# A change to a kernel

A Trainium2 kernel in Tile for eight cores. Each change is traced through the code before it is run; then its result is given, and at the end why.

## The inputs

From the reference program:

~~~python
kernel_name = 'mk_recurrent_d1_jaxref_r8_8102f9'
~~~

The reference program's inputs, by name, type and shape, before any split over the cores:

~~~text
L0_attn_x: bfloat16 [8, 1024, 128]
L0_attn_W_qk: bfloat16 [128, 1024]
L0_attn_b_qk: bfloat16 [1024]
L0_attn_W_v: bfloat16 [128, 512]
L0_attn_b_v: bfloat16 [512]
L0_attn_W_out: bfloat16 [512, 128]
L0_attn_b_out: bfloat16 [128]
L0_attn_ln_gamma: bfloat16 [128]
L0_attn_ln_beta: bfloat16 [128]
L0_ffn_Wg: bfloat16 [8, 128]
L0_ffn_W1: bfloat16 [8, 256, 128]
L0_ffn_b1: bfloat16 [8, 256]
L0_ffn_W2: bfloat16 [8, 256, 128]
L0_ffn_b2: bfloat16 [8, 256]
L0_ffn_W3: bfloat16 [8, 128, 256]
L0_ffn_b3: bfloat16 [8, 128]
~~~

## The kernel

This version passes the check below. Parts that the changes do not touch are left out, as marked.

~~~python
from concourse import mybir
import concourse.bass as bass
BF = mybir.dt.bfloat16
F32 = mybir.dt.float32
U32 = mybir.dt.uint32
I32 = mybir.dt.int32
AF = mybir.ActivationFunctionType
ALU = mybir.AluOpType
AX = mybir.AxisListType
P = 128
NT = 8
H = 8
NE = 8
CAP = 384
NSLOT = NE * CAP
EPS = 1e-5
SHIFT = 40.0
RS2 = 2 ** -0.5
BURST = 26
def input_shard_spec():
    return {"L0_attn_x": (("core_a", "core_b", "hbm"), None, None)}
def kernel(tc, ins, outs):
    body(tc, ins, outs)
def body(tc, ins, outs):
    nc = tc.nc
    out = outs[0]
    x = ins["L0_attn_x"]
    V, A, G, T, SP = nc.vector, nc.scalar, nc.gpsimd, nc.tensor, nc.sync
    with tc.sbuf_pool(name="c", bufs=1) as c, tc.sbuf_pool(name="w", bufs=2) as w, \
            tc.tile_pool(name="dr", bufs=1, space=bass.MemoryType.DRAM) as dr, \
            tc.psum_pool(name="ps_s", bufs=2) as ps_s, tc.psum_pool(name="ps_o", bufs=2) as ps_o, \
            tc.psum_pool(name="ps_m", bufs=2) as ps_m:
        y_t = {}
        def mt(shape, dt, name):
            while len(lag) >= (1 if y_t else 2):
                lag.pop(0)()
            return ps_m.tile(shape, dt, name=name, tag="m")
        bad = c.tile([1, 1], I32, name="bad")
        region = tc.manual_schedule()
        region.__enter__()
        x_sb = c.tile([P, NT, P], BF, name="x_sb")
        xv = x[0, :, :].rearrange("(p t) d -> p t d", p=P)
        SP.dma_start(out=x_sb[:, 0:4, :], in_=xv[:, 0:4, :])
        SP.dma_start(out=x_sb[:, 4:8, :], in_=xv[:, 4:8, :])
        wqk = c.tile([P, 1024], BF, name="wqk")
        SP.dma_start(out=wqk[:], in_=ins["L0_attn_W_qk"][:, :])
        wg_n = c.tile([NE, P], BF, name="wg_n")
        SP.dma_start(out=wg_n[:], in_=ins["L0_ffn_Wg"][:, :])
        bqk = c.tile([4, 256], BF, name="bqk")
        SP.dma_start(out=bqk[:], in_=ins["L0_attn_b_qk"][:].rearrange("(c f) -> c f", c=4))
        wv = c.tile([P, 512], BF, name="wv")
        SP.dma_start(out=wv[:], in_=ins["L0_attn_W_v"][:, :])
        A.preload_act_table(AF.Sqrt)
        ident = c.tile([P, P], BF, name="ident")
        G.memset(ident[:], 0.0)
        G.affine_select(out=ident[:], in_=ident[:], pattern=[[-1, P]], compare_op=ALU.not_equal,
                        fill=1.0, base=0, channel_multiplier=1)
        zer = c.tile([P, 3 * P], BF, name="zer")
        V.memset(zer[:], 0.0)
        epst = c.tile([P, 1], F32, name="epst")
        V.memset(epst[:], EPS)
        xg_d = dr.tile([NSLOT, P], BF, name="xg_d")
        eo_d = dr.tile([NSLOT, P], BF, name="eo_d")
        SP.dma_start(out=xg_d[:, :].rearrange("(p a r) h -> p a (r h)", p=P, a=8),
                     in_=zer[:].unsqueeze(1).to_broadcast([P, 8, 3 * P]))
        w1T = c.tile([P, 1, 2048], BF, name="w1T")
        w2T = c.tile([P, 1, 2048], BF, name="w2T")
        w3T = c.tile([P, 2, 1024], BF, name="w3T")
        SP.dma_start_transpose(out=w1T[:], in_=ins["L0_ffn_W1"][:, :, :].rearrange("e f h -> (e f) h"))
        SP.dma_start_transpose(out=w2T[:], in_=ins["L0_ffn_W2"][:, :, :].rearrange("e f h -> (e f) h"))
        b1n = c.tile([NE, 256], BF, name="b1n")
        SP.dma_start(out=b1n[:], in_=ins["L0_ffn_b1"][:, :])
        b2n = c.tile([NE, 256], BF, name="b2n")
        SP.dma_start(out=b2n[:], in_=ins["L0_ffn_b2"][:, :])
        wo = c.tile([P, 4, P], BF, name="wo")
        SP.dma_start(out=wo[:], in_=ins["L0_attn_W_out"][:, :].rearrange("(c p) h -> p c h", p=P))
        SP.dma_start_transpose(out=w3T[:], in_=ins["L0_ffn_W3"][:, :, :].rearrange("e h f -> (e h) f"))
        bvn = c.tile([4, P], BF, name="bvn")
        SP.dma_start(out=bvn[:], in_=ins["L0_attn_b_v"][:].rearrange("(c f) -> c f", c=4))
        bo = c.tile([1, P], BF, name="bo")
        SP.dma_start(out=bo[:], in_=ins["L0_attn_b_out"][:].rearrange("(o h) -> o h", o=1))
        bet = c.tile([P, P], BF, name="bet")
        SP.dma_start(out=bet[:], in_=ins["L0_attn_ln_beta"][:].rearrange("(o h) -> o h", o=1).broadcast_to([P, P]))
        b3b = c.tile([P, NE * P], BF, name="b3b")
        SP.dma_start(out=b3b[:], in_=ins["L0_ffn_b3"][:, :].rearrange("(o e) h -> o (e h)", o=1).broadcast_to([P, NE * P]))
        gam = c.tile([P, P], BF, name="gam")
        SP.dma_start(out=gam[:], in_=ins["L0_attn_ln_gamma"][:].rearrange("(o h) -> o h", o=1).broadcast_to([P, P]))
        iotaE = c.tile([P, 2, NT, NE], U32, name="iotaE")
        G.iota(iotaE[:], pattern=[[0, 2 * NT], [1, NE]], base=0, channel_multiplier=0)
        eC = c.tile([P, NT, NE], F32, name="eC")
        G.iota(eC[:], pattern=[[0, NT], [CAP, NE]], base=0, channel_multiplier=0, allow_small_or_imprecise_dtypes=True)
        onesP = c.tile([P, P], BF, name="onesP")
        G.memset(onesP[:], 1.0)
        lst = c.tile([P, P], BF, name="lst")
        G.affine_select(out=lst[:], in_=onesP[:], pattern=[[1, P]], compare_op=ALU.is_gt,
                        fill=0.0, base=0, channel_multiplier=-1)
        st = c.tile([P, NT, 3], F32, name="st")
        rstd = c.tile([P, NT], F32, name="rstd")
        xn = c.tile([P, NT, P], BF, name="xn")
        xnT = c.tile([P, NT * P], BF, name="xnT")
        xT = c.tile([P, NT * P], BF, name="xT")
        def stats(pr):
            V.bn_stats(out=st[:, 2 * pr:2 * pr + 2, :].rearrange("p a b -> p (a b)"),
                       in_=x_sb[:, 2 * pr:2 * pr + 2, :].rearrange("p t d -> p d t"))
        sd = c.tile([P, NT], F32, name="sd")
        def sdev(hf):
            sl = slice(4 * hf, 4 * hf + 4)
            A.activation(out=sd[:, sl], in_=st[:, sl, 2], func=AF.Sqrt, bias=epst[:], scale=1.0 / P)
        def recip(hf):
            sl = slice(4 * hf, 4 * hf + 4)
            V.reciprocal(out=rstd[:, sl], in_=sd[:, sl])
        units_on = []
        def warm(n, cols=384):
            ps = ps_o.tile([P, 1, 512], F32, name="o", tag="o") if units_on else ps_s.tile([P, 2, 512], F32, name="s", tag="s")
            for _ in range(n):
                T.matmul(ps[:, 0, 0:cols], zer[:, 0:P], zer[:, 0:cols], start=True, stop=True)
        def norm_x(eng, t):
            eng.tensor_scalar(out=xn[:, t, :], in0=x_sb[:, t, :], scalar1=st[:, t, 1:2], scalar2=rstd[:, t:t + 1],
                              op0=ALU.subtract, op1=ALU.mult)
        lag = []
        hold = [False]
        def evict_later(f):
            if hold[0]:
                lag.append(f)
            else:
                f()
        def flush():
            while lag:
                lag.pop(0)()
        def trans(dst, srcs, name, pool=None):
            n = len(srcs)
            tp = mt([P, 512], BF, name) if pool is None else pool.tile([P, 2048], BF, name="s", tag="s")
            for i, s in enumerate(srcs):
                T.transpose(tp[:, i * P:(i + 1) * P], s, ident[:])
            evict_later(lambda: V.tensor_copy(out=dst, in_=tp[:, 0:n * P]))
        qT = [c.tile([P, 1024], BF, name=f"qT{i}") for i in range(4)]
        kT = [c.tile([P, 1024], BF, name=f"kT{i}") for i in range(4)]
        vA = c.tile([P, NT, H, 65], BF, name="vA")
        wqk_v = wqk[:].rearrange("p (c f j) -> p c f j", c=4, j=2)
        bqf = c.tile([P, 2, 4], F32, name="bqf")
        def proj(i, j, hf, eng="v"):
            ps = mt([P, 512], F32, "pj")
            T.matmul(ps[:], wqk_v[:, i, :, j], xnT[:, hf * 512:(hf + 1) * 512], start=True, stop=True)
            dst = (qT if j == 0 else kT)[i][:, hf * 512:(hf + 1) * 512]
            evict_later(lambda: V.tensor_scalar(out=dst, in0=ps[:], scalar1=bqf[:, j, i:i + 1], scalar2=None, op0=ALU.add))
        def proj_v(t):
            ps = mt([P, 512], F32, "pv_")
            T.matmul(ps[:], xnT[:, t * P:(t + 1) * P], wv[:], start=True, stop=True)
            evict_later(lambda: V.tensor_copy(out=vA[:, t, :, 0:64], in_=ps[:].rearrange("p (h d) -> p h d", h=H)))
# ... lines 150 to 158 left out
        NU = len(units)
        s_tiles, p_tiles = {}, {}
        emitted = set()
        def S(u):
            emitted.add(u)
            i, t0, nt, kts, b, _ = units[u]
            Q = nt * P
            s = ps_s.tile([P, 2, 512], F32, name="s", tag="s")
            for k, kt in enumerate(kts):
                for a in range(2):
                    T.matmul(s[:, a, k * Q:(k + 1) * Q], kT[i][a * 64:(a + 1) * 64, kt * P:(kt + 1) * P],
                             qT[i][a * 64:(a + 1) * 64, t0 * P:(t0 + nt) * P], start=True, stop=True)
            s_tiles[u] = s
        def E(u):
            pt = w.tile([P, 2, 512], BF, name="pt", tag="pt", bufs=16)
            A.activation(out=pt[:], in_=s_tiles.pop(u)[:], func=AF.Exp, scale=0.125, bias=-SHIFT)
            p_tiles[u] = pt
        o_tiles = {}
        oT = [c.tile([P, 1024], BF, name=f"oT{i}") for i in range(4)]
        rcall = c.tile([P, 2, 4, NT], F32, name="rcall")
        def PV(*us):
            for a in range(2):
                for u in us:
                    i, t0, nt, kts, b, k0 = units[u]
                    Q = nt * P
                    one = nt <= 2
                    if b not in o_tiles:
                        o_tiles[b] = [ps_o.tile([P, 512], F32, name="o", tag="o") for _ in range(1 if one else 2)]
                    pt = p_tiles[u]
                    o = o_tiles[b][0 if one else a]
                    for k, kt in enumerate(kts):
                        for j in range(nt):
                            off = ((a * nt + j) if one else j) * 65
                            T.matmul(o[:, off:off + 65], pt[:, a, k * Q + j * P:k * Q + (j + 1) * P], vA[:, kt, 2 * i + a, :],
                                     start=(kt == 0 and j == 0 and (a == 0 or not one)), stop=(kt == NT - 1 and j == nt - 1 and (a == 1 or not one)))
            for u in us:
                p_tiles.pop(u)
        on_t = {}
        dma_blks = (0, 1, 2, 3)
        def onorm(b):
            for f in onorm_ops(b):
                f()
        def onorm_ops(b):
            ops = []
            i, t0, nt, _, _ = blks[b]
            on = w.tile([P, nt, 2, 64], BF, name="on", tag="on")
            ob = o_tiles.pop(b)
            na = 2 // len(ob)
            for n, o in enumerate(ob):
                ov = o[:, 0:na * nt * 65].rearrange("p (a j d) -> p a j d", a=na, j=nt)
                rc = rcall[:, n * na:(n + 1) * na, i, t0:t0 + nt]
                ops.append(lambda ov=ov, rc=rc: V.reciprocal(out=rc, in_=ov[:, :, :, 64]))
                ops.append(lambda n=n, ov=ov, rc=rc: V.tensor_tensor(
                    out=on[:, :, n * na:(n + 1) * na, :].rearrange("p j a d -> p a j d"), in0=ov[:, :, :, 0:64],
                    in1=rc.unsqueeze(3).to_broadcast([P, na, nt, 64]), op=ALU.mult))
            on_t[b] = on
            return ops
        def otrans(b, pool=None):
            i, t0, nt, _, _ = blks[b]
            on = on_t.pop(b)
            if b in dma_blks:
                for j in range(nt):
                    SP.dma_start_transpose(out=oT[i][:, (t0 + j) * P:(t0 + j + 1) * P].unsqueeze(1), in_=on[:, j, :, :].rearrange("p a d -> p (a d)"))
                return
            trans(oT[i][:, t0 * P:(t0 + nt) * P], [on[:, j, :, :].rearrange("p a d -> p (a d)") for j in range(nt)], "tpo", pool)
        wgT = c.tile([P, 2 * NE], BF, name="wgT")
        slot = c.tile([P, 2, NT], U32, name="slot")
        w12 = c.tile([P, 2, NT], F32, name="w12")
        gt = {}
        def g_wg(part):
            if part == 0:
                gt["sm"] = c.tile([NE, 1], F32, name="wgs")
                V.tensor_reduce(out=gt["sm"][:], in_=wg_n[:], op=ALU.add, axis=AX.X)
            elif part == 1:
                gt["nm"] = c.tile([NE, 1], F32, name="wgm")
                V.tensor_scalar(out=gt["nm"][:], in0=gt["sm"][:], scalar1=1.0 / P, scalar2=None, op0=ALU.mult)
            else:
                nm = gt["nm"]
                hl = c.tile([NE, 2, P], BF, name="wghl")
# ... lines 238 to 240 left out
        def biasT():
            tp = mt([P, 512], BF, "tpg")
            bv = bqk[:].rearrange("c (f j) -> c f j", j=2)
            for j in range(2):
                T.transpose(tp[:, 4 * j:4 * j + 4], bv[:, :, j], ident[0:4, 0:4])
            V.tensor_copy(out=bqf[:], in_=tp[:, 0:8].rearrange("p (j c) -> p j c", j=2))
        def g_wgT():
            tp = mt([P, 512], BF, "tpg")
            for j in range(2):
                T.transpose(tp[:, 8 * j:8 + 8 * j], gt["hl"][:, j, :], ident[0:8, 0:8])
            V.tensor_copy(out=wgT[:], in_=tp[:, 0:16])
        def g_logits():
            lp = mt([P, NT, NE], F32, "lp")
            for t in range(NT):
                for j in range(2):
                    T.matmul(lp[:, t, :], xT[:, t * P:(t + 1) * P], wgT[:, j * NE:(j + 1) * NE], start=(j == 0), stop=(j == 1))
            lg = c.tile([P, NT, NE], F32, name="lg")
            V.tensor_copy(out=lg[:], in_=lp[:])
            gt["lg"] = lg
        def g_top():
            m8 = c.tile([P, NT, 8], F32, name="m8")
            for t in range(NT):
                V.max(out=m8[:, t, :], in_=gt["lg"][:, t, :])
            gt["m8"] = m8
        def g_idx():
            i8 = c.tile([P, NT, 8], U32, name="i8")
            gt["i8"] = i8
            for t in range(NT):
                V.max_index(out=i8[:, t, :], in_max=gt["m8"][:, t, :], in_values=gt["lg"][:, t, :])
        def g_mask():
            mk = c.tile([P, 2, NT, NE], BF, name="mk")
            V.tensor_tensor(out=mk[:], in0=iotaE[:], op=ALU.is_equal,
                            in1=gt["i8"][:, :, 0:2].rearrange("p t k -> p k t").unsqueeze(3).to_broadcast([P, 2, NT, NE]))
            gt["mk"] = mk
        def g_sum():
            mk = gt["mk"]
            M = c.tile([P, NT, NE], BF, name="M")
            V.tensor_tensor(out=M[:], in0=mk[:, 0, :, :], in1=mk[:, 1, :, :], op=ALU.add)
            gt["M"] = M
        def g_pos():
            M = gt["M"]
            pp = mt([P, NT, NE], F32, "pp")
            T.matmul(pp[:, :, :], lst[:], M[:, :, :], start=True, stop=False)
            for dd in range(1, NT):
                T.matmul(pp[:, dd:NT, :], onesP[:], M[:, 0:NT - dd, :], start=False, stop=(dd == NT - 1))
            posC = c.tile([P, NT, NE], F32, name="posC")
            V.tensor_tensor(out=posC[:], in0=pp[:], in1=eC[:], op=ALU.add)
            gt["posC"] = posC
        def g_slot1():
            ms = c.tile([P, 2, NT, NE], F32, name="ms")
            V.tensor_tensor(out=ms[:], in0=gt["posC"][:].unsqueeze(1).to_broadcast([P, 2, NT, NE]), in1=gt["mk"][:], op=ALU.mult)
            gt["ms"] = ms
        def g_slot2():
            slf = c.tile([P, 2, NT], F32, name="slf")
            V.tensor_reduce(out=slf[:], in_=gt["ms"][:], op=ALU.add, axis=AX.X)
            V.tensor_copy(out=slot[:], in_=slf[:])
        def pop1():
            if lag:
                lag.pop(0)()
        scat = []
        def g_scatter():
            for t in range(NT):
                for k in range(2):
                    ins_ = G.indirect_dma_start(out=xg_d[:, :], out_offset=bass.IndirectOffsetOnAxis(ap=slot[:, k, t:t + 1], axis=0),
                                                in_=xn[:, t, :], in_offset=None, oob_is_err=False)
                    if scat:
                        tc.declare_no_dep(ins_.ins, group="scat", reason="scatters write disjoint rows")
                    ins_ = ins_.ins
                    tc.add_to_no_dep_group("scat", ins_)
                    scat.append(ins_)
        gd = c.tile([P, NT], F32, name="gd")
        gw = c.tile([P, NT], F32, name="gw")
        def g_w1():
            V.tensor_tensor(out=gd[:], in0=gt["m8"][:, :, 0], in1=gt["m8"][:, :, 1], op=ALU.subtract)
            V.tensor_tensor(out=gd[:], in0=gd[:], in1=rstd[:], op=ALU.mult)
        def g_w2():
            A.activation(out=gw[:], in_=gd[:], func=AF.Tanh, scale=0.5)
        okt = c.tile([P, 2], F32, name="okt")
        def check_counts():
            pm = w.tile([P, NT, NE], F32, name="pm")
            mx = w.tile([P, 1], F32, name="pmx")
            V.tensor_tensor(out=pm[:], in0=gt["posC"][:], in1=eC[:], op=ALU.subtract)
            V.tensor_tensor(out=pm[:], in0=pm[:], in1=gt["M"][:], op=ALU.mult)
            V.tensor_reduce(out=mx[:], in_=pm[:].rearrange("p t e -> p (t e)"), op=ALU.max, axis=AX.X)
            V.tensor_scalar(out=okt[:, 0:1], in0=mx[:], scalar1=CAP - 0.5, scalar2=None, op0=ALU.is_lt)
        okr = c.tile([P, 8 * NT], F32, name="okr")
        def check_sums(part):
            rc = rcall[:].rearrange("p a i t -> p (a i t)")
            if part == 0:
                V.tensor_scalar(out=okr[:], in0=rc, scalar1=1e25, scalar2=okt[:, 0:1], op0=ALU.is_le, op1=ALU.mult)
            elif part == 1:
                V.scalar_tensor_tensor(out=okr[:], in0=rc, scalar=1e-30, in1=okr[:], op0=ALU.is_ge, op1=ALU.mult)
            else:
                V.tensor_reduce(out=gt["r", 6][:, 2 * P:2 * P + 1], in_=okr[:], op=ALU.min, axis=AX.X)
        def g_weights():
            for k in range(2):
                V.tensor_scalar(out=w12[:, k, :], in0=gw[:], scalar1=0.5 - k, scalar2=0.5, op0=ALU.mult, op1=ALU.add)
        bT = c.tile([P, 2, 2, NE], F32, name="bT")
        cst = c.tile([P, P], BF, name="cst")
        G.memset(cst[:], 0.0)
        xgT = c.tile([P, NE, CAP], BF, name="xgT")
        sg, hTs = {}, {}
        def consts():
            tp = mt([P, 512], BF, "tpc")
            for k, bn in enumerate((b1n, b2n)):
                bv = bn[:].rearrange("e (c f) -> e f c", c=2)
                for cc in range(2):
                    o = (k * 2 + cc) * 8
                    T.transpose(tp[:, o:o + 8], bv[:, :, cc], ident[0:8, 0:8])
            T.transpose(tp[:, 32:36], bvn[:], ident[0:4, 0:4])
            V.tensor_copy(out=bT[:].rearrange("p k c e -> p (k c e)"), in_=tp[:, 0:32])
            bvb = c.tile([P, 4], BF, name="bvb")
            V.tensor_copy(out=bvb[:], in_=tp[:, 32:36])
            gt["bvb"] = bvb
        def consts2():
            cp = mt([1, P], F32, "cp")
            for i in range(4):
                T.matmul(cp[:], gt["bvb"][:, i:i + 1], wo[:, i, :], start=(i == 0), stop=(i == 3))
            V.tensor_tensor(out=cst[0:1, :], in0=cp[:], in1=bo[:], op=ALU.add)
        def xload():
            for q in range(4):
                ld = SP.dma_start_transpose(out=xgT[:, 2 * q:2 * q + 2, :].rearrange("p a b -> p (a b)").unsqueeze(1),
                                            in_=xg_d[2 * q * CAP:(2 * q + 2) * CAP, :])
                for si in scat:
                    tc.add_manual_dep(ld.ins, si.name,
                                      mybir.DependencyInfo(mybir.DependencyClass.Sync, mybir.DependencyReason.DATA), reason="all scattered rows")
        def silu(e):
            g = ps_s.tile([P, 2, 512], F32, name="s", tag="s")
            sg[e] = w.tile([P, 2, CAP], BF, name="sg", tag="sg", bufs=8)
            for fc in range(2):
                T.matmul(g[:, fc, 0:CAP], w1T[:, 0, (2 * e + fc) * P:(2 * e + fc + 1) * P], xgT[:, e, :], start=True, stop=True)
            for fc in range(2):
                A.activation(out=sg[e][:, fc, :], in_=g[:, fc, 0:CAP], func=AF.Silu, bias=bT[:, 0, fc, e:e + 1], scale=1.0)
        def vhalf(e, fc):
            if fc == 0:
                hTs[e] = w.tile([P, 2, CAP], BF, name="hT", tag="hT", bufs=8)
            v = mt([P, CAP], F32, "v")[:]
            n = 2 * e + fc
            T.matmul(v, w2T[:, 0, n * P:(n + 1) * P], xgT[:, e, :], start=True, stop=True)
            V.scalar_tensor_tensor(out=hTs[e][:, fc, :], in0=v, scalar=bT[:, 1, fc, e:e + 1], in1=sg[e][:, fc, :], op0=ALU.add, op1=ALU.mult)
        def eout(e):
            flush()
            eo = mt([P, 3, P], F32, "eo")
            for j in range(3):
                for fc in range(2):
                    T.matmul(eo[:, j, :], hTs[e][:, fc, j * P:(j + 1) * P], w3T[:, fc, e * P:(e + 1) * P], start=(fc == 0), stop=(fc == 1))
            eos = w.tile([P, 3, P], BF, name="eos", tag="eos", bufs=3)
            V.tensor_tensor(out=eos[:], in0=eo[:], in1=b3b[:, e * P:(e + 1) * P].unsqueeze(1).to_broadcast([P, 3, P]), op=ALU.add)
            SP.dma_start(out=eo_d[e * CAP:(e + 1) * CAP, :].rearrange("(j p) h -> p j h", p=P), in_=eos[:])
        G2 = c.tile([P, NT, P], F32, name="G2")
        U2 = c.tile([P, NT, P], F32, name="U2")
        bx = c.tile([P, NT, P], F32, name="bx")
        eg = c.tile([P, NT, 2, P], BF, name="eg")
        mo = c.tile([P, NT, P], F32, name="mo")
        def gather():
            for t in range(NT):
                for k in range(2):
                    G.indirect_dma_start(out=eg[:, t, k, :], out_offset=None, in_=eo_d[:, :],
                                         in_offset=bass.IndirectOffsetOnAxis(ap=slot[:, k, t:t + 1], axis=0), oob_is_err=False)
        def comb_ops(t):
            return [lambda: V.tensor_scalar(out=mo[:, t, :], in0=eg[:, t, 0, :], scalar1=w12[:, 0, t:t + 1], scalar2=None, op0=ALU.mult),
                    lambda: V.scalar_tensor_tensor(out=mo[:, t, :], in0=eg[:, t, 1, :], scalar=w12[:, 1, t:t + 1], in1=mo[:, t, :],
                                                   op0=ALU.mult, op1=ALU.add)]
        def comb(t):
            for f in comb_ops(t):
                f()
        def weave(a, b):
            while a or b:
                if a:
                    a.pop(0)()
                if b:
                    b.pop(0)()
        gamc = c.tile([P, P], F32, name="gamc")
        gth = c.tile([P, NT, P], F32, name="gth")
        gz = c.tile([P, NT, P], F32, name="gz")
        def z0(t0, nt):
            sl = slice(t0, t0 + nt)
            A.activation(out=gth[:, sl, :], in_=mo[:, sl, :], func=AF.Tanh, scale=0.5)
        def z2(t0, nt):
            sl = slice(t0, t0 + nt)
            V.scalar_tensor_tensor(out=gz[:, sl, :], in0=gth[:, sl, :], scalar=1.0, in1=mo[:, sl, :], op0=ALU.add, op1=ALU.mult)
        def z3(t0, nt, eng):
            sl = slice(t0, t0 + nt)
            eng.tensor_tensor(out=U2[:, sl, :], in0=gz[:, sl, :], in1=bx[:, sl, :], op=ALU.mult)
        def z4(t0, nt, eng):
            sl = slice(t0, t0 + nt)
            eng.tensor_tensor(out=G2[:, sl, :], in0=gz[:, sl, :], in1=gamc[:].unsqueeze(1).to_broadcast([P, nt, P]), op=ALU.mult)
        def z5(t0, nt, eng):
            sl = slice(t0, t0 + nt)
            eng.tensor_tensor(out=U2[:, sl, :], in0=U2[:, sl, :], in1=x_sb[:, sl, :], op=ALU.add)
        def ymm(t0, nt, j, pairs=range(4)):
            if t0 not in y_t:
                y_t[t0] = mt([P, nt, P], F32, "y")
            y = y_t[t0]
            sl = slice((t0 + j) * P, (t0 + j + 1) * P)
            if 0 in pairs:
                T.matmul(y[:, j, :], onesP[:], cst[:], start=(j == 0), stop=False)
            for i in pairs:
                T.matmul(y[:, j, :], oT[i][:, sl], wo[:, i, :], start=False, stop=(i == 3 and j == nt - 1))
        def ostat(t0, nt):
            y = y_t[t0]
            if ("o", t0) not in gt:
                gt["o", t0] = (c.tile([P, nt, 3], F32, name=f"st2_{t0}"), c.tile([P, nt], F32, name=f"rs2_{t0}"))
            st2, rs2 = gt["o", t0]
            if nt == 1:
                s6 = c.tile([P, 6], F32, name=f"s6_{t0}")
                V.bn_stats(out=s6[:], in_=y[:, 0, :])
                V.bn_aggr(out=st2[:, 0, 1:3], in_=s6[:])
            else:
                for j in range(0, nt, 2):
                    V.bn_stats(out=st2[:, j:j + 2, :].rearrange("p a b -> p (a b)"), in_=y[:, j:j + 2, :].rearrange("p t d -> p d t"))
        def newton_ops(t0, nt, eng):
            st2, y = gt["o", t0]
            if ("nw", t0) not in gt:
                gt["nw", t0] = (c.tile([P, nt], F32, name=f"ve2_{t0}"), c.tile([P, nt], F32, name=f"nwa_{t0}"))
            v, a = gt["nw", t0]
            ops = [lambda: eng.tensor_scalar(out=v[:], in0=st2[:, :, 2], scalar1=1.0 / P, scalar2=EPS, op0=ALU.mult, op1=ALU.add),
                   lambda: eng.tensor_scalar(out=y[:].bitcast(I32), in0=v[:].bitcast(I32), scalar1=-0.5, scalar2=1597463007.0,
                                             op0=ALU.mult, op1=ALU.add)]
            for _ in range(2):
                ops += [lambda: eng.tensor_tensor(out=a[:], in0=y[:], in1=y[:], op=ALU.mult),
                        lambda: eng.scalar_tensor_tensor(out=a[:], in0=a[:], scalar=-0.5, in1=v[:], op0=ALU.mult, op1=ALU.mult),
                        lambda: eng.scalar_tensor_tensor(out=y[:], in0=a[:], scalar=1.5, in1=y[:], op0=ALU.add, op1=ALU.mult)]
            return ops
        def onewton(t0, nt, eng):
            weave(newton_ops(t0, nt, eng), [])
        def osqrt(t0):
            st2, rs2 = gt["o", t0]
            A.activation(out=rs2[:], in_=st2[:, :, 2], func=AF.Sqrt, bias=epst[:], scale=1.0 / P)
        def orecip(t0):
            rs2 = gt["o", t0][1]
            V.reciprocal(out=rs2[:], in_=rs2[:])
        tmps = {}
        SENDS = [0, 2, 4, 6]
        def make_res():
            for t0 in SENDS:
                pad = 2 if t0 == 6 else 0
                gt["r", t0] = c.tile([P, 2 * P + pad], BF, name=f"res{t0}")
                gt["e", t0] = c.tile([P, 8, 2 * P + pad], BF, name=f"every{t0}")
            G.memset(gt["r", 6][:, 2 * P:], 0.0)
        def otmp(t0, j):
            if (t0, j) not in tmps:
                tmps[t0, j] = tmp = w.tile([P, P], F32, name="tmp", tag="tmp", bufs=4)
                V.scalar_tensor_tensor(out=tmp[:], in0=y_t[t0][:, j, :], scalar=gt["o", t0][0][:, j, 1:2], in1=G2[:, t0 + j, :], op0=ALU.subtract, op1=ALU.mult)
        def ofin(t0, nt, j):
            st2, rs2 = gt["o", t0]
            res, col = gt["r", t0 + j - j % 2], (j % 2) * P
            otmp(t0, j)
            tmp = tmps.pop((t0, j))
            V.scalar_tensor_tensor(out=res[:, col:col + P], in0=tmp[:], scalar=rs2[:, j:j + 1], in1=U2[:, t0 + j, :], op0=ALU.mult, op1=ALU.add)
            if j == nt - 1:
                y_t.pop(t0)
        def collective():
            return tc.collective(replica_groups=[list(range(8))], shared_outs=[gt["e", t0][:] for t0 in SENDS], sems=len(SENDS))
        def osend(cc, t0):
            every, recv = gt["e", t0], cc.sems[t0 // 2]
            gt["inc", t0] = cc.remote_dma_broadcast_einops(every[:], gt["r", t0][:], remote_sem=recv, repeat="R p f -> S p R f")
        def oarrive(cc, t0):
            cc.wait_inc(cc.sems[t0 // 2], gt["inc", t0], acquire=[gt["e", t0][:]])
        def ostore(t0):
            SP.dma_start(out=out[:, :, :].rearrange("r (p t) h -> p r (t h)", p=P)[:, :, t0 * P:(t0 + 2) * P], in_=gt["e", t0][:, :, 0:2 * P])
        outblk = [(0, 4), (4, 2), (6, 2)]
        def slow():
            for t in range(NT):
                for i in range(4):
                    on = w.tile([P, 2, 64], BF, name="fon", tag="fon")
                    for a in range(2):
                        r = slice(a * 64, (a + 1) * 64)
                        s = ps_s.tile([P, 2, 512], F32, name="s", tag="s")
                        for k in range(2):
                            T.matmul(s[:, k, :], qT[i][r, t * P:(t + 1) * P], kT[i][r, k * 512:(k + 1) * 512], start=True, stop=True)
                        nb = w.tile([P, 1], F32, name="fnb", tag="fnb")
                        V.tensor_reduce(out=nb[:], in_=s[:].rearrange("p a b -> p (a b)"), op=ALU.max, axis=AX.X)
                        V.tensor_scalar(out=nb[:], in0=nb[:], scalar1=-0.125, scalar2=None, op0=ALU.mult)
                        pe = w.tile([P, 2, 512], BF, name="pt", tag="pt", bufs=16)
                        A.activation(out=pe[:], in_=s[:], func=AF.Exp, scale=0.125, bias=nb[:])
                        tp = ps_o.tile([P, 1024], BF, name="o", tag="o")
                        for k in range(NT):
                            T.transpose(tp[:, k * P:(k + 1) * P], pe[:].rearrange("p a b -> p (a b)")[:, k * P:(k + 1) * P], ident[:])
                        pT = w.tile([P, 2, 512], BF, name="pt", tag="pt", bufs=16)
# ... lines 521 to 525 left out
                        rc = w.tile([P, 1], F32, name="frc", tag="frc")
# ... lines 527 to 536 left out
            for e in range(NE):
                for hf in range(2):
                    sl = slice(hf * 512, (hf + 1) * 512)
                    g = ps_s.tile([P, 2, 512], F32, name="s", tag="s")
                    ge = w.tile([P, 2, 512], BF, name="pt", tag="pt", bufs=16)
                    h = w.tile([P, 2, 512], BF, name="pt", tag="pt", bufs=16)
# ... lines 543 to 549 left out
                    for j in range(4):
# ... lines 551 to 554 left out
                        tm = w.tile([P, P], F32, name="ftm", tag="ftm")
# ... lines 556 to 575 left out
        def fast():
# ... lines 577 to 579 left out
            raw = [ps_o.tile([P, 1024], BF, name="o", tag="o") for _ in range(2)]
# ... lines 581 to 584 left out
            sdev(0)
            A.activation(out=xT[:, 0:512], in_=raw[0][:, 0:512], func=AF.Copy)
            warm(3, 256)
            for t in range(4, 8):
# ... lines 589 to 600 left out
            norm_x(G, 6)
            tpn = mt([P, 512], BF, "tpn")
            for t in range(4):
                T.transpose(tpn[:, t * P:(t + 1) * P], xns[t], ident[:])
# ... lines 605 to 609 left out
            kq = [ps_s.tile([P, 2, 512], F32, name="s", tag="s") for _ in range(2)]
            T.matmul(kq[0][:, 0, 0:P], wqk_v[:, 0, :, 1], xnT[:, 0:P], start=True, stop=True)
            q0 = mt([P, 512], F32, "pj")
            T.matmul(q0[:, 0:256], wqk_v[:, 0, :, 0], xnT[:, 0:256], start=True, stop=True)
            T.matmul(kq[1][:, 0, 0:256], wqk_v[:, 0, :, 0], xnT[:, 256:512], start=True, stop=True)
            A.activation(out=kT[0][:, 0:P], in_=kq[0][:, 0, 0:P], func=AF.Identity, bias=bqf[:, 1, 0:1], scale=1.0)
            A.activation(out=qT[0][:, 256:512], in_=kq[1][:, 0, 0:256], func=AF.Identity, bias=bqf[:, 0, 0:1], scale=1.0)
            V.tensor_scalar(out=qT[0][:, 0:256], in0=q0[:, 0:256], scalar1=bqf[:, 0, 0:1], scalar2=None, op0=ALU.add)
            A.activation(out=xT[:, 512:1024], in_=raw[1][:, 0:512], func=AF.Copy)
            kr = mt([P, 384], F32, "pj")
            T.matmul(kr[:], wqk_v[:, 0, :, 1], xnT[:, P:512], start=True, stop=True)
            V.tensor_scalar(out=kT[0][:, P:512], in0=kr[:], scalar1=bqf[:, 1, 0:1], scalar2=None, op0=ALU.add)
            S(0)
            tpn = mt([P, 512], BF, "tpn")
            for t in range(4, 8):
                T.transpose(tpn[:, (t - 4) * P:(t - 3) * P], xns[t], ident[:])
# ... lines 626 to 629 left out
            F = {}
            units_on.append(1)
            def at(u, *fs):
                F.setdefault(u, []).extend(fs)
            at(0, lambda: proj(0, 1, 1), lambda: S(2), g_wgT, lambda: warm(2, 256))
            at(1, g_logits, lambda: warm(3, 256))
# ... lines 636 to 643 left out
            at(14, g_w1, consts)
            at(16, g_w2)
            at(17, lambda: proj(1, 1, 1))
            at(19, g_weights)
            at(20, xload)
            at(21, lambda: proj(1, 0, 1))
            def burst():
                vs = [(e, fc) for e in range(NE) for fc in range(2)]
                def some(n):
                    for _ in range(n):
                        vhalf(*vs.pop(0))
                for e in range(NE):
                    silu(e)
                    if e == NE - 1:
                        S(BURST + 1)
                    some([0, 2, 2, 1, 2, 2, 1, 2][e])
                S(BURST + 2)
                for u in (22, 23):
                    PV(u)
                    some(1)
                return [lambda: (some(1), eout(0)), lambda: (some(1), eout(1))] + [lambda e=e: eout(e) for e in range(2, NE)]
            at(23, lambda: proj(2, 1, 0))
            at(25, lambda: proj(2, 0, 0))
            at(22, lambda: proj(2, 1, 1))
            at(36, lambda: proj(3, 1, 0))
            at(37, lambda: proj(3, 0, 0))
            at(15, consts2)
            at(41, lambda: proj(3, 1, 1))
            at(43, lambda: proj(2, 0, 1))
            at(44, lambda: proj(3, 0, 1))
            at(19, check_counts)
            at(30, lambda: G.tensor_tensor(out=bx[:], in0=xn[:], in1=bet[:].unsqueeze(1).to_broadcast([P, NT, P]), op=ALU.add),
               lambda: G.tensor_scalar(out=bx[:], in0=bx[:], scalar1=0.5 * RS2, scalar2=None, op0=ALU.mult),
               lambda: G.tensor_scalar(out=gamc[:], in0=gam[:], scalar1=0.5 * RS2, scalar2=None, op0=ALU.mult))
            at(35, gather)
            for t in range(4):
                at(43 + t, lambda t=t: comb(t))
            at(49, lambda: comb(4))
            at(50, lambda: comb(5))
            at(48, lambda: z0(0, 4))
            at(49, lambda: z2(0, 4))
            at(50, lambda: [f(0, 4, G) for f in (z3, z5)])
            at(52, lambda: ostat(0, 4), lambda: weave(newton_ops(0, 4, V), onorm_ops(6) + [lambda: z4(0, 2, V), lambda: z4(2, 2, V)] + comb_ops(6) + comb_ops(7)))
            at(53, lambda: z0(4, 2))
            at(56, lambda: z0(6, 2))
            pvs = {}
            for b, (i, t0, nt, u0, n) in enumerate(blks):
                for k in range(n):
                    if b < 6:
                        s_ = [[6, 7, 8, 9, 10, 11, 12, 13], [16, 16, 17, 18, 18, 19, 20, 20],
                              [22, 22, 23, 24, 24, 25, BURST, BURST], [35, 35, 36, 36, 37, 37, 38, 38],
                              [40, 40, 41, 41, 42, 42, 43, 43], [45, 45, 46, 46, 47, 47, 48, 48]][b][k]
                    elif b == len(blks) - 1:
                        s_ = u0 + k + 1
                    else:
                        s_ = u0 + k + 1
                    s_ = max(s_, u0 + k + 1)
                    if s_ != BURST:
                        pvs.setdefault(s_, []).append(u0 + k)
                last = s_
                if b < len(blks) - 1:
                    at(last + (1 if b == 0 else 7 if b == 2 else 0), lambda b=b: b in (6, 7, 8) or onorm(b))
                    at(last + {1: 1, 2: 9, 3: 1, 7: 1, 8: 99}.get(b, 2), lambda b=b: otrans(b))
            for j in range(4):
                at(47 + j, lambda j=j: ymm(0, 4, j, range(3)))
                at(51, lambda j=j: ymm(0, 4, j, range(3, 4)))
            cx = []
            at(40, make_res)
            def enter():
                gt["cx"] = collective()
                cx.append(gt["cx"].__enter__())
            for j in (0, 2):
                at(53 + 3 * (j // 2), lambda j=j: [f(*g) for f, g in ((otmp, (0, j)), (otmp, (0, j + 1)), (ofin, (0, 4, j)), (ofin, (0, 4, j + 1)))])
            at(53, enter)
            for j in range(2):
                at(63, lambda j=j: ymm(6, 2, j, range(2)))
            at(54, lambda: osend(cx[0], 0))
            at(56, lambda: osend(cx[0], 2))
            at(56, lambda: z2(4, 2), lambda: [f(4, 2, G) for f in (z3, z4, z5)])
            for pairs in (range(3), range(3, 4)):
                for j in range(2):
                    at(58, lambda j=j, pairs=pairs: ymm(4, 2, j, pairs))
            at(58, lambda: oarrive(cx[0], 0), lambda: ostore(0), lambda: oarrive(cx[0], 2), lambda: ostore(2))
            at(58, lambda: ostat(4, 2), lambda: z2(6, 2), lambda: [f(6, 2, G) for f in (z3, z4, z5)])
            at(60, lambda: weave(newton_ops(4, 2, V), [lambda: None] * 2 + onorm_ops(8)), lambda: otmp(4, 0), lambda: otmp(4, 1),
               lambda: ofin(4, 2, 0), lambda: ofin(4, 2, 1), lambda: osend(cx[0], 4))
            first = {b[3] + b[4]: [lambda n=n: onorm(n)] for n, b in enumerate(blks) if n == 7}
            first.update({u: [lambda u=u: S(u + 2)] for u in [58]})
            ahead = {u: [lambda u=u: S(u + 2)] for u in [*range(1, 10), *range(27, 35)]}
            seq = []
            for u in range(NU):
                if u + 1 < NU and u + 1 not in emitted and u != BURST:
                    S(u + 1)
                E(u)
                for f in ahead.get(u, []):
                    f()
                PV(*pvs.get(u, []))
                hold[0] = u < 58
                flush()
                for f in first.get(u, []) + F.get(u, []):
                    f()
                if u == BURST:
                    flush()
                    hold[0] = False
                    seq = burst()
                elif seq:
                    seq.pop(0)()
            A.preload_act_table(AF.Sqrt)
            PV(*pvs.get(NU, []))
            hold[0] = True
            otrans(8)
            onorm(len(blks) - 1)
            flush()
            check_sums(0)
            otrans(len(blks) - 1, ps_s)
            for j in range(2):
                ymm(6, 2, j, range(2, 3))
            flush()
            hold[0] = False
            check_sums(1)
            check_sums(2)
            for j in range(2):
                ymm(6, 2, j, range(3, 4))
            ostat(6, 2)
            osqrt(6)
            otmp(6, 0)
            otmp(6, 1)
            orecip(6)
            ofin(6, 2, 0)
            ofin(6, 2, 1)
            osend(cx[0], 6)
            oarrive(cx[0], 4)
            oarrive(cx[0], 6)
            gt["cx"].__exit__(None, None, None)
            ostore(4)
            ostore(6)
            okm = c.tile([P, 1], BF, name="okm")
            V.tensor_reduce(out=okm[:], in_=gt["e", 6][:, :, 2 * P], op=ALU.min, axis=AX.X)
            fp = mt([1, 1], F32, "fp")
            T.matmul(fp[:], okm[:], onesP[:, 0:1], start=True, stop=True)
            V.tensor_scalar(out=bad[:], in0=fp[:], scalar1=P - 0.5, scalar2=None, op0=ALU.is_lt)
        fast()
        region.__exit__(None, None, None)
        flag = nc.values_load(bad[0:1, 0:1], min_val=0, max_val=1)
        with tc.If(flag != 0):
            slow()
~~~

## The check

Each version is built for the chip and then run in the instruction-level simulator with its race detector on. The run must end, and the outputs must be finite and agree with the reference within bounds. A version can fail by a data race, a semaphore race, a deadlock, NaN or inf, wrong values, a read of memory that it has not written, or a refusal by the build. The simulator fills memory that was never written with NaN and refuses most reads of bytes that still belong to an earlier tile. Tile gives a tile its slot at its first write; tiles of one tag take their slots in the order in which the code first writes them, while other ready work may be reordered; a deadlock over slots is found when the kernel is built.

## Change 1, to the kernel above

~~~diff
--- before.py
+++ after.py
@@ -16,7 +16,7 @@
 EPS = 1e-5
 SHIFT = 40.0
 RS2 = 2 ** -0.5
-BURST = 26
+E0 = 27
 def input_shard_spec():
     return {"L0_attn_x": (("core_a", "core_b", "hbm"), None, None)}
 def kernel(tc, ins, outs):
@@ -339,7 +339,7 @@
         cst = c.tile([P, P], BF, name="cst")
         G.memset(cst[:], 0.0)
         xgT = c.tile([P, NE, CAP], BF, name="xgT")
-        sg, hTs = {}, {}
+        hTs = {}
         def consts():
             tp = mt([P, 512], BF, "tpc")
             for k, bn in enumerate((b1n, b2n)):
@@ -364,29 +364,39 @@
                 for si in scat:
                     tc.add_manual_dep(ld.ins, si.name,
                                       mybir.DependencyInfo(mybir.DependencyClass.Sync, mybir.DependencyReason.DATA), reason="all scattered rows")
-        def silu(e):
-            g = ps_s.tile([P, 2, 512], F32, name="s", tag="s")
-            sg[e] = w.tile([P, 2, CAP], BF, name="sg", tag="sg", bufs=8)
-            for fc in range(2):
-                T.matmul(g[:, fc, 0:CAP], w1T[:, 0, (2 * e + fc) * P:(2 * e + fc + 1) * P], xgT[:, e, :], start=True, stop=True)
-            for fc in range(2):
-                A.activation(out=sg[e][:, fc, :], in_=g[:, fc, 0:CAP], func=AF.Silu, bias=bT[:, 0, fc, e:e + 1], scale=1.0)
+        gbs, ths, gvs = {}, {}, {}
+        def ghalf(e, fc):
+            if fc == 0:
+                gbs[e] = w.tile([P, 2, CAP], BF, name="gb", tag="gb", bufs=3)
+            gp = mt([P, CAP], F32, "g")
+            T.matmul(gp[:], w1T[:, 0, (2 * e + fc) * P:(2 * e + fc + 1) * P], xgT[:, e, :], start=True, stop=True)
+            dst = gbs[e][:, fc, :]
+            evict_later(lambda: V.tensor_scalar(out=dst, in0=gp[:], scalar1=bT[:, 0, fc, e:e + 1], scalar2=None, op0=ALU.add))
+        def gtanh(e):
+            ths[e] = w.tile([P, 2, CAP], F32, name="th", tag="th", bufs=3)
+            A.activation(out=ths[e][:], in_=gbs[e][:], func=AF.Tanh, scale=0.5)
         def vhalf(e, fc):
             if fc == 0:
-                hTs[e] = w.tile([P, 2, CAP], BF, name="hT", tag="hT", bufs=8)
-            v = mt([P, CAP], F32, "v")[:]
+                gvs[e] = w.tile([P, 2, CAP], BF, name="gv", tag="gv", bufs=3)
+            v = mt([P, CAP], F32, "v")
             n = 2 * e + fc
-            T.matmul(v, w2T[:, 0, n * P:(n + 1) * P], xgT[:, e, :], start=True, stop=True)
-            V.scalar_tensor_tensor(out=hTs[e][:, fc, :], in0=v, scalar=bT[:, 1, fc, e:e + 1], in1=sg[e][:, fc, :], op0=ALU.add, op1=ALU.mult)
+            T.matmul(v[:], w2T[:, 0, n * P:(n + 1) * P], xgT[:, e, :], start=True, stop=True)
+            dst, src = gvs[e][:, fc, :], gbs[e][:, fc, :]
+            evict_later(lambda: V.scalar_tensor_tensor(out=dst, in0=v[:], scalar=bT[:, 1, fc, e:e + 1], in1=src, op0=ALU.add, op1=ALU.mult))
+        def hmul(e, eng):
+            hTs[e] = w.tile([P, 2, CAP], BF, name="hT", tag="hT", bufs=4)
+            eng.scalar_tensor_tensor(out=hTs[e][:], in0=ths[e][:], scalar=1.0, in1=gvs[e][:], op0=ALU.add, op1=ALU.mult)
         def eout(e):
-            flush()
             eo = mt([P, 3, P], F32, "eo")
             for j in range(3):
                 for fc in range(2):
                     T.matmul(eo[:, j, :], hTs[e][:, fc, j * P:(j + 1) * P], w3T[:, fc, e * P:(e + 1) * P], start=(fc == 0), stop=(fc == 1))
-            eos = w.tile([P, 3, P], BF, name="eos", tag="eos", bufs=3)
-            V.tensor_tensor(out=eos[:], in0=eo[:], in1=b3b[:, e * P:(e + 1) * P].unsqueeze(1).to_broadcast([P, 3, P]), op=ALU.add)
-            SP.dma_start(out=eo_d[e * CAP:(e + 1) * CAP, :].rearrange("(j p) h -> p j h", p=P), in_=eos[:])
+            def ev():
+                eos = w.tile([P, 3, P], BF, name="eos", tag="eos", bufs=3)
+                V.scalar_tensor_tensor(out=eos[:], in0=eo[:], scalar=0.5, in1=b3b[:, e * P:(e + 1) * P].unsqueeze(1).to_broadcast([P, 3, P]),
+                                       op0=ALU.mult, op1=ALU.add)
+                SP.dma_start(out=eo_d[e * CAP:(e + 1) * CAP, :].rearrange("(j p) h -> p j h", p=P), in_=eos[:])
+            evict_later(ev)
         G2 = c.tile([P, NT, P], F32, name="G2")
         U2 = c.tile([P, NT, P], F32, name="U2")
         bx = c.tile([P, NT, P], F32, name="bx")
@@ -647,21 +657,12 @@
             at(19, g_weights)
             at(20, xload)
             at(21, lambda: proj(1, 0, 1))
-            def burst():
-                vs = [(e, fc) for e in range(NE) for fc in range(2)]
-                def some(n):
-                    for _ in range(n):
-                        vhalf(*vs.pop(0))
-                for e in range(NE):
-                    silu(e)
-                    if e == NE - 1:
-                        S(BURST + 1)
-                    some([0, 2, 2, 1, 2, 2, 1, 2][e])
-                S(BURST + 2)
-                for u in (22, 23):
-                    PV(u)
-                    some(1)
-                return [lambda: (some(1), eout(0)), lambda: (some(1), eout(1))] + [lambda e=e: eout(e) for e in range(2, NE)]
+            for e in range(NE):
+                at(E0 + 2 * e, lambda e=e: ghalf(e, 0), lambda e=e: ghalf(e, 1))
+                at(E0 + 2 * e + 1, lambda e=e: vhalf(e, 0), lambda e=e: vhalf(e, 1), lambda e=e: gtanh(e))
+                at(E0 + 2 * e + 2, lambda e=e: hmul(e, G))
+                at(E0 + 2 * e + 4, lambda e=e: eout(e))
+            at(E0 + 19, gather)
             at(23, lambda: proj(2, 1, 0))
             at(25, lambda: proj(2, 0, 0))
             at(22, lambda: proj(2, 1, 1))
@@ -672,67 +673,61 @@
             at(43, lambda: proj(2, 0, 1))
             at(44, lambda: proj(3, 0, 1))
             at(19, check_counts)
-            at(30, lambda: G.tensor_tensor(out=bx[:], in0=xn[:], in1=bet[:].unsqueeze(1).to_broadcast([P, NT, P]), op=ALU.add),
-               lambda: G.tensor_scalar(out=bx[:], in0=bx[:], scalar1=0.5 * RS2, scalar2=None, op0=ALU.mult),
+            at(2, lambda: G.tensor_tensor(out=bx[:], in0=xn[:], in1=bet[:].unsqueeze(1).to_broadcast([P, NT, P]), op=ALU.add),
+               lambda: G.tensor_scalar(out=bx[:], in0=bx[:], scalar1=0.5 * RS2, scalar2=None, op0=ALU.mult))
+            at(26,
                lambda: G.tensor_scalar(out=gamc[:], in0=gam[:], scalar1=0.5 * RS2, scalar2=None, op0=ALU.mult))
-            at(35, gather)
             for t in range(4):
-                at(43 + t, lambda t=t: comb(t))
-            at(49, lambda: comb(4))
-            at(50, lambda: comb(5))
-            at(48, lambda: z0(0, 4))
-            at(49, lambda: z2(0, 4))
-            at(50, lambda: [f(0, 4, G) for f in (z3, z5)])
-            at(52, lambda: ostat(0, 4), lambda: weave(newton_ops(0, 4, V), onorm_ops(6) + [lambda: z4(0, 2, V), lambda: z4(2, 2, V)] + comb_ops(6) + comb_ops(7)))
-            at(53, lambda: z0(4, 2))
-            at(56, lambda: z0(6, 2))
+                at([52, 54, 56, 57][t], lambda t=t: comb(t))
+            at(52, lambda: onorm(6))
+            at(58, lambda: z0(0, 4), lambda: z2(0, 4), lambda: [f(0, 4, V) for f in (z3, z5)])
+            at(59, lambda: ostat(0, 4), lambda: weave(newton_ops(0, 4, V), [lambda: z4(0, 2, V), lambda: z4(2, 2, V)]))
+            at(60, lambda: comb(4))
+            at(61, lambda: comb(5), lambda: z0(4, 2), lambda: z2(4, 2), lambda: [f(4, 2, V) for f in (z3, z4, z5)])
             pvs = {}
             for b, (i, t0, nt, u0, n) in enumerate(blks):
                 for k in range(n):
                     if b < 6:
                         s_ = [[6, 7, 8, 9, 10, 11, 12, 13], [16, 16, 17, 18, 18, 19, 20, 20],
-                              [22, 22, 23, 24, 24, 25, BURST, BURST], [35, 35, 36, 36, 37, 37, 38, 38],
-                              [40, 40, 41, 41, 42, 42, 43, 43], [45, 45, 46, 46, 47, 47, 48, 48]][b][k]
+                              [22, 22, 23, 24, 24, 25, 26, 26], [31, 32, 33, 34, 35, 36, 37, 38],
+                              [39, 40, 40, 41, 42, 43, 43, 44], [45, 45, 46, 46, 47, 47, 48, 48]][b][k]
                     elif b == len(blks) - 1:
                         s_ = u0 + k + 1
                     else:
                         s_ = u0 + k + 1
                     s_ = max(s_, u0 + k + 1)
-                    if s_ != BURST:
-                        pvs.setdefault(s_, []).append(u0 + k)
+                    pvs.setdefault(s_, []).append(u0 + k)
                 last = s_
                 if b < len(blks) - 1:
-                    at(last + (1 if b == 0 else 7 if b == 2 else 0), lambda b=b: b in (6, 7, 8) or onorm(b))
-                    at(last + {1: 1, 2: 9, 3: 1, 7: 1, 8: 99}.get(b, 2), lambda b=b: otrans(b))
+                    at(last + (1 if b == 0 else 0 if b == 2 else 0), lambda b=b: b in (6, 7, 8) or onorm(b))
+                    at(last + {1: 1, 2: 3, 3: 1, 7: 1, 8: 99}.get(b, 2), lambda b=b: otrans(b))
             for j in range(4):
-                at(47 + j, lambda j=j: ymm(0, 4, j, range(3)))
-                at(51, lambda j=j: ymm(0, 4, j, range(3, 4)))
+                at(53 + j, lambda j=j: ymm(0, 4, j, range(3)))
+                at(57, lambda j=j: ymm(0, 4, j, range(3, 4)))
             cx = []
             at(40, make_res)
             def enter():
                 gt["cx"] = collective()
                 cx.append(gt["cx"].__enter__())
+            at(60, enter)
             for j in (0, 2):
-                at(53 + 3 * (j // 2), lambda j=j: [f(*g) for f, g in ((otmp, (0, j)), (otmp, (0, j + 1)), (ofin, (0, 4, j)), (ofin, (0, 4, j + 1)))])
-            at(53, enter)
+                at(60 + j // 2, lambda j=j: [f(*g) for f, g in ((otmp, (0, j)), (otmp, (0, j + 1)), (ofin, (0, 4, j)), (ofin, (0, 4, j + 1)))],
+                   lambda j=j: osend(cx[0], j))
+            for pairs in (range(3), range(3, 4)):
+                for j in range(2):
+                    at(62, lambda j=j, pairs=pairs: ymm(4, 2, j, pairs))
+            at(62, lambda: oarrive(cx[0], 0), lambda: ostore(0), lambda: oarrive(cx[0], 2), lambda: ostore(2))
+            at(62, lambda: ostat(4, 2))
+            at(63, lambda: weave(newton_ops(4, 2, V), [lambda: None] * 2 + onorm_ops(8)), lambda: otmp(4, 0), lambda: otmp(4, 1),
+               lambda: ofin(4, 2, 0), lambda: ofin(4, 2, 1), lambda: osend(cx[0], 4))
             for j in range(2):
                 at(63, lambda j=j: ymm(6, 2, j, range(2)))
-            at(54, lambda: osend(cx[0], 0))
-            at(56, lambda: osend(cx[0], 2))
-            at(56, lambda: z2(4, 2), lambda: [f(4, 2, G) for f in (z3, z4, z5)])
-            for pairs in (range(3), range(3, 4)):
-                for j in range(2):
-                    at(58, lambda j=j, pairs=pairs: ymm(4, 2, j, pairs))
-            at(58, lambda: oarrive(cx[0], 0), lambda: ostore(0), lambda: oarrive(cx[0], 2), lambda: ostore(2))
-            at(58, lambda: ostat(4, 2), lambda: z2(6, 2), lambda: [f(6, 2, G) for f in (z3, z4, z5)])
-            at(60, lambda: weave(newton_ops(4, 2, V), [lambda: None] * 2 + onorm_ops(8)), lambda: otmp(4, 0), lambda: otmp(4, 1),
-               lambda: ofin(4, 2, 0), lambda: ofin(4, 2, 1), lambda: osend(cx[0], 4))
+            at(63, lambda: comb(6), lambda: comb(7), lambda: z0(6, 2), lambda: z2(6, 2), lambda: [f(6, 2, G) for f in (z3, z4, z5)])
             first = {b[3] + b[4]: [lambda n=n: onorm(n)] for n, b in enumerate(blks) if n == 7}
             first.update({u: [lambda u=u: S(u + 2)] for u in [58]})
-            ahead = {u: [lambda u=u: S(u + 2)] for u in [*range(1, 10), *range(27, 35)]}
-            seq = []
+            ahead = {u: [lambda u=u: S(u + 2)] for u in range(1, 10)}
             for u in range(NU):
-                if u + 1 < NU and u + 1 not in emitted and u != BURST:
+                if u + 1 < NU and u + 1 not in emitted:
                     S(u + 1)
                 E(u)
                 for f in ahead.get(u, []):
@@ -742,12 +737,6 @@
                 flush()
                 for f in first.get(u, []) + F.get(u, []):
                     f()
-                if u == BURST:
-                    flush()
-                    hold[0] = False
-                    seq = burst()
-                elif seq:
-                    seq.pop(0)()
             A.preload_act_table(AF.Sqrt)
             PV(*pvs.get(NU, []))
             hold[0] = True
~~~

### Trace

1. Hunks in order.
 - `BURST` becomes `E0 = 27`.
 - `sg` goes.
 - `silu` is replaced by `ghalf` (tag "m" PSUM, tag "gb" bufs=3) and `gtanh` (tag "th", F32, bufs=3). `vhalf` writes tag "gv" (bufs=3). The new `hmul` writes "hT" (bufs 8 to 4). `eout` defers its eviction.
 - `burst()` becomes per-unit `at` entries. `gather` moves from 35 to 46.
 - `bx` moves to u=2 and `gamc` to 26. The comb, z, ostat and newton work moves to 52..63.
 - The PV tables of blocks 2, 3 and 4 change, as do the onorm(2)/otrans(2) offsets.
 - `ymm`, `enter`, `ofin`, `osend` and `oarrive` move later.
 - `ahead` loses 27..34, and the burst branch in the main loop goes.

2. Space. Old "sg" took 8*2*384*2 = 12288 B and "hT" 12288 B, 24576 in all. New: gb 4608, th 3*2*384*4 = 9216, gv 4608, hT 6144, total 24576. The total is unchanged to the byte. PSUM pools keep their tags and counts, and `gp` and `v` use 1536 B of a 2 KiB bank.

3. Is the algebra right? gb = g + b1, th = tanh(gb/2), gv = (v + b2)*gb, hT = (th + 1)*gv. Since silu(g) = g*0.5*(1 + tanh(g/2)), hT is twice the wanted product. `eout` applies `scalar=0.5` to the matmul only and then adds b3b unscaled, so the result is right apart from two extra BF roundings of g and gv. A bf16 rounding is of the same kind as the one already on hT.

4. Deferred evictions: can `gtanh` read gb before it is written? For e=0, u=27: `ghalf(0,0)` takes an "m" tile and queues its closure; `ghalf(0,1)` calls `mt` with lag length 1, below 2, so it takes the second slot; lag is then 2. At u=28 `flush()` runs before F, writing both halves of gb. Then vhalf(0,0) and vhalf(0,1) queue, and `gtanh(0)` reads a complete gb. At u=29 flush writes gv, then `hmul(0, G)` reads th and gv. At u=31 `eout(0)` reads hT. Middle e=4: 35, 36, 37, 39. Last e=7: 41, 42, 43, 45. The closures bind `dst`, `src`, `gp`, `v`, `e` and `fc` inside their own function calls, so no late-binding mix-up arises. Each read follows its write in code order.

5. Slots of "m". A third `mt` in one u finds lag at 2 and pops the oldest before its tile is first written, so at most one unevicted tile exists beside the new one. From 53 to 61 `y_t` holds one slot; `mt` then pops the whole lag, leaving the other slot for otrans(6) at 54 and otrans(7) at 57. At 61 `ofin(0,4,3)` pops y_t[0], before ymm(4,...) at 62. At 63 the list runs the entry with ofin(4,2,1) before the ymm(6,...) entry, because its `at` call comes first. So only one y is ever live. No slot cycle.

6. Slots of the new tags. gb(e) is last read at the flush of 27+2e+2 and gb(e+3) is first written at the flush of 27+2e+7. th(e) dies at 29+2e, and th(e+3) is written at 34+2e. hT(e) is read at 31+2e, and hT(e+4) is written at 37+2e. All are free in order.

7. PV tables and "pt" (16). With u0 = 16, 24, 32, 40 the floors `u0+k+1` never exceed the listed new values (block 3: 25..32 against 31..38; block 4: 33..40 against 39,40,40,...,44). Outstanding pt at E(30): 31 issued less 24 consumed = 7. At E(38): 39-31 = 8. At E(44): 45-39 = 6. All below 16. The block layout itself sits in left-out lines; eight units each for blocks 0..5, then four each to 64, is inferred from the tables and `first`/`onorm` points.

8. "o" tiles (2). Block 2 ends at 26 and `onorm(2)` runs in F at 26; block 3 begins at 31. onorm(3) at 38 precedes block 4 at 39; onorm(4) at 44 precedes block 5 at 45; onorm(5) at 48 precedes block 6 at 49. Block 6 normalises at 52 after its last PV at 52, and block 7 at 56 through `first`. Block 8 holds one slot until `onorm_ops(8)` at 63 while block 9 (61..64) uses the other. Two slots suffice, and that late move does not starve block 9.

9. "on" tiles and otrans. on(2) is written at 26 and read at 29; on(3) at 38/39; on(4) at 44/46; on(5) at 48/50; on(6) at 52/54; on(7) at 56/57; on(8) at 63 and after the loop. ymm(0,4,...) runs 53..57, after oT of blocks 0..5. ymm(4,2) at 62 follows 57. Each projection still precedes its block, since proj entries are unchanged and S runs no earlier than before.

10. S and ps_s. Without burst, S(27) is emitted at u=26 and S(28) at 27; E pops each. The 58 entry emits S(60), so two s tiles (59, 60) fill the two slots, as formerly. The silu tiles no longer compete.

11. eo_d and gather. eout(7) queues at 45; the flush at 46 issues its `SP.dma_start`, then F at 46 runs `gather`. DMAs on a queue complete in no guaranteed order, as the Trainium skill's DMA page says, so a semaphore is needed; eo_d is a pool tile, whose write/read dependencies are tracked. comb(0) comes at 52.

12. Tail. comb(0..3) at 52, 54, 56, 57 write mo before z0(0,4) at 58. U2 (z5) is done at 58, G2 (z4) and newton at 59, then otmp/ofin at 60 and 61. At 60 the list order is comb(4), `enter`, otmp/ofin, `osend(cx[0], 0)`, so cx exists. comb(5), z0..z5(4,2) come at 61; otmp(4) at 63 follows ostat at 62. `oarrive` of 0 and 2 at 62 waits for sends every core has issued at 60 and 61, before any wait. sems index t0//2 stays unique per send. tmp tiles (4) hold at most two at once.

13. bx at u=2 reads xn and bet. xn is filled before the unit loop (norm calls partly left out, but the printed transposes of t=4..7 precede it); bet comes by an early DMA. gam likewise for gamc at 26.

14. Is `hmul` legal on GpSimd? All operands are SBUF (th F32, gv and hT BF), so the ban on PSUM is kept. Two SBUF inputs share a read port with VectorE, which costs time only. The Trainium skill does not say whether `scalar_tensor_tensor` in particular is accepted there; `newton_ops` takes an `eng`, yet it is only called with V. This stays a residual doubt.

15. Activation sets. The printed Silu call goes; the skill's ScalarE page puts tanh with exp in one set, and Sqrt remains preloaded after the loop. `gtanh` uses `scale=0.5` with no bias, like the existing Tanh calls.

16. Weighing. No trace reached a fault. The riskiest new access is gtanh's read of a gb evicted through `lag`; it is closed by `flush()` at the head of each unit's work. The remaining doubts are GpSimd acceptance of `hmul` and unseen uses of removed names. The forecast is a pass.

Verdict before the run: it passes the check (chance of passing: 82 in 100).

### Result

The version was refused by the build.

~~~text
ValueError: I-883: Engine Pool is invalid for TensorScalarPtr instruction. Must be DVE. A scalar_tensor_tensor runs only on the Vector engine (DVE), and the compiler refuses the program. Use nc.vector.scalar_tensor_tensor
~~~

## Trying a fix

The message says that a scalar_tensor_tensor, built as a TensorScalarPtr instruction, was issued on Pool, while only the Vector engine (DVE) runs it. The change adds `eng.scalar_tensor_tensor(out=hTs[e][:], ...)` in `hmul` and schedules it with `lambda e=e: hmul(e, G)`, where `G` is `nc.gpsimd`. So all eight experts issue the refused form; step 14 left this open as a doubt. At the other printed places `z2`, `vhalf`, `eout`, `check_sums`, `ofin`, `otmp` and `comb_ops` name `V`, and `newton_ops` receives `V`; the operations that `z3`, `z4` and `z5` put on `G` are tensor_tensor. The repair can supply the Vector engine for `hmul`. Passing `V` at its one call keeps the fused form, its fp32 sum and the place in the unit schedule, whereas two plain Pool operations would need an intermediate result.

~~~diff
--- before.py
+++ after.py
@@ -661,5 +661,5 @@
                 at(E0 + 2 * e, lambda e=e: ghalf(e, 0), lambda e=e: ghalf(e, 1))
                 at(E0 + 2 * e + 1, lambda e=e: vhalf(e, 0), lambda e=e: vhalf(e, 1), lambda e=e: gtanh(e))
-                at(E0 + 2 * e + 2, lambda e=e: hmul(e, G))
+                at(E0 + 2 * e + 2, lambda e=e: hmul(e, V))
                 at(E0 + 2 * e + 4, lambda e=e: eout(e))
             at(E0 + 19, gather)
~~~

The engine named by the message now receives all eight calls. `hmul(e)` still follows `gtanh(e)` and the flush that writes gv, so Vector waits only for earlier Scalar work, and no slot cycle arises. Both inputs are SBUF tiles starting at partition 0, and no tile or byte is added. The refusal came during the build, so a later fault in the moved collective, gather or output work may have been hidden; the recount found none, which leaves a pass likely. Chance of passing: 82 in 100.

The patched version passed the check.

The run confirms that the check accepts `hmul` on Vector with the rest of the change in place; the patched version was not run on a chip. The patch cures the fault and gives up the product's place on `G`. A `G.tensor_scalar` add before a `G.tensor_tensor` product could keep it there. "Vector waits only for earlier Scalar work" is false: `hmul(4)` also waits until Tensor's matmuls in `eout(0)` have read the "hT" slot.

## Why change 1 failed

The rule comes from the build's message: the Vector engine alone accepts `scalar_tensor_tensor`, wherever its operands lie. Before the change, `vhalf` formed the product itself through `V.scalar_tensor_tensor`, and the printed work on `G` held no such operation. Pool already ran `tensor_tensor` and `tensor_scalar` on `bx`, so the engine was fit for elementwise work, but not for the fused form.

On a chip. The build refuses this version, so no program exists and nothing reaches a chip.

The trace in hindsight. Step 14 had the right line in hand and left it open. It then argued from memory and port sharing, and step 16 counted the matter as a residual doubt beneath a pass. Operand placement does not show that an engine has the opcode. The printed code gave a hint: every earlier `scalar_tensor_tensor` ran on `V`, while the work sent to `G` used `tensor_tensor`, `tensor_scalar`, `iota`, `memset`, `affine_select` or indirect DMA. The `eng` argument of `newton_ops` was noted as only ever `V`, yet no conclusion was drawn.

Three details are off without bearing on the refusal. Step 9 says "S runs no earlier than before", but S(27), once emitted inside `burst` after the other work of u=26, now comes at the head of u=26; the last projection printed for pair 1 is at 21. Step 6 dates the first write of gb(e+3) to a flush, but at u=37 and u=41 the `mt` call of a projection evicts the first half of gb(5) and gb(7) already in that unit, still after the old tile's last read. Step 12 lets `oarrive` wait; `cc.wait_inc` only announces the count, and it is the later `ostore` read of the acquired buffer that waits.

The patched version passed with the moved schedule otherwise as it was, so the refusal hid no second fault that the check finds.

To carry over. When a change issues an operation on another engine than before, check that this engine accepts that very instruction: `scalar_tensor_tensor` is Vector-only, while the passing code already runs `tensor_tensor` and `tensor_scalar` on GpSimd.
